# A change to a kernel

A Trainium2 kernel in raw Bass. Each change is traced through the code before it is run; then its result is given, and at the end why.

## The inputs

From the reference program:

~~~python
kernel_name = 'mk_seq_postln_d2_jaxref_r8_f668f7'
~~~

The reference program's inputs, by name, type and shape:

~~~text
L0_attn_inp: float32 [16, 256, 128]
L0_attn_W_in: float32 [128, 512]
L0_attn_conv_w: float32 [4, 1, 256]
L0_attn_conv_b: float32 [256]
L0_attn_W_x: float32 [256, 32]
L0_attn_W_dt: float32 [256, 256]
L0_attn_b_dt: float32 [256]
L0_attn_W_out: float32 [256, 128]
L0_attn_A: float32 [256, 16]
L0_attn_D: float32 [256]
L0_ffn_w_gate: float32 [352, 128]
L0_ffn_w_up: float32 [352, 128]
L0_ffn_w_down: float32 [128, 352]
L1_attn_Wq: float32 [128, 128]
L1_attn_Wk: float32 [128, 128]
L1_attn_Wv: float32 [128, 128]
L1_attn_Wo: float32 [128, 128]
L1_attn_lambda_q1: float32 [8]
L1_attn_lambda_k1: float32 [8]
L1_attn_lambda_q2: float32 [8]
L1_attn_lambda_k2: float32 [8]
L1_attn_ln_w: float32 [16]
L1_attn_ln_b: float32 [16]
L1_ffn_k0: bool [256, 512]
L1_ffn_k1: bool [512, 512]
L1_ffn_k2: bool [512, 128]
L1_ffn_s0: float32 []
L1_ffn_s1: float32 []
L1_ffn_s2: float32 []
~~~

## The kernel

This version passes the check below. Parts that the changes do not touch are left out, as marked.

~~~python
import math
from contextlib import ExitStack
import concourse.bass as bass
from concourse import mybir
ALU = mybir.AluOpType
ACT = mybir.ActivationFunctionType
AX = mybir.AxisListType
F32 = mybir.dt.float32
BF16 = mybir.dt.bfloat16
I32 = mybir.dt.int32
U8 = mybir.dt.uint8
P = 128
BATCH, SEQ, DM = 16, 256, 128
TILES = BATCH * SEQ // P
GT = 4
GTOK = GT * P
# ... lines 17 to 20 left out
def layout(sizes):
    at, out = 0, {}
# ... lines 23 to 26 left out
MAMBA_COLS, MAMBA_N = layout([
    ("w_in", 2 * DI), ("w_x3", CH * 96), ("w_dt", CH * DI), ("w_out", CH * DM),
    ("conv_w", CH * TAPS), ("conv_b", CH), ("b_dt", CH), ("skip", CH), ("decay", CH * NS),
])
HID = 352
# ... lines 32 to 38 stand in the diff
STACK, MAX_ROW = 72, 96
KB_N = (2 + 4) * 512 + 4 * DM
LAMBDA_INIT = 0.8 - 0.6 * math.exp(-0.3 * 12)
def wait(eng, sem, value):
    if not (isinstance(value, int) and value <= 0):
        eng.wait_ge(sem, value)
def min_group(a, b):
    return min(a, b) if isinstance(a, int) else a
class Ctx:
    pass
def layer_norm_stats(dve, nc, r, stats, mv, veps, chain, base):
    tiles = r.shape[1]
    for j in range(tiles):
        last = nc.vector.bn_stats(stats[:, j, :], r[:, j, :])
# ... lines 53 to 56 left out
        last = nc.vector.bn_aggr(mv[:, j, :], stats[:, j, :])
# ... lines 58 to 61 left out
        last = nc.vector.tensor_scalar(out[:, j, :], r[:, j, :], mv[:, j, 0:1], rstd[:, j:j + 1],
                                       ALU.subtract, ALU.mult)
    last.then_inc(done, 1)
def mamba_phase(nc, k):
# ... lines 66 to 72 left out
    with ctx:
        def sb(name, shape, dt=F32):
            return ctx.enter_context(nc.sbuf_tensor("m_" + name, shape, dt))
        def ps(name, shape, dt=F32):
            return ctx.enter_context(nc.psum_tensor("m_" + name, shape, dt))
        def sem(name):
            return ctx.enter_context(nc.semaphore("m_" + name))
        prm = k.mprm
        def col(name):
            a, b = MAMBA_COLS[name]
            return prm[:, a:b]
        w_in, w_x3, w_dt, w_out = col("w_in"), col("w_x3"), col("w_dt"), col("w_out")
        conv_w, conv_b, b_dt, skip, decay = (col(x) for x in ("conv_w", "conv_b", "b_dt", "skip", "decay"))
        ident = k.ident[:]
# ... lines 87 to 95 left out
        xT = sb("xT", [P, GTOK])
# ... lines 97 to 111 left out
        veps = sb("veps", [P, GT])
        rstd = sb("rstd", [P, GT])
# ... lines 114 to 125 left out
        xT_ready = sem("xT_ready")
# ... lines 127 to 145 left out
        r_ready = sem("r_ready")
        stat_chain = sem("stat_chain")
        rstd_ready = sem("rstd_ready")
        norm_chain = sem("norm_chain")
# ... lines 150 to 196 left out
            def leave(m, p):
                dve.wait_ge(acc_done, UNITS * (m + 1))
                for c in range(CH):
                    nc.vector.tensor_tensor(yg[:, c], yac[c][:], gate[:, p, c], ALU.mult).then_inc(y_step, 1)
            def residual(m):
                dve.wait_ge(out_ready, m + 1)
                nc.vector.scalar_tensor_tensor(
                    out=r[:].rearrange("p a b -> p (a b)"),
                    in0=k.x_all[:, bass.ds(GT * m, GT), :].rearrange("p a b -> p (a b)"), scalar=2.0,
                    in1=pp[0][:], op0=ALU.mult, op1=ALU.add).then_inc(r_ready, 1)
# ... lines 207 to 210 left out
            def normalize(m):
                dve.wait_ge(rstd_ready, m + 1)
                normalize_tiles(nc, k.x_all[:, bass.ds(GT * m, GT), :], r, mv, rstd, norm_chain)
# ... lines 214 to 219 left out
            def body(n, p, scans, pre, post):
                steps = [prepare(n + 1, 1 - p)] if pre else []
                steps += [finish(n - 1, 1 - p)] if post else []
                for i in range(UNITS):
                    if scans:
                        scan(n, i, p)
                        if i:
                            times_c(n, i - 1, isinstance(n, int) and n == 0 and i - 1 < RH)
                    for st in steps:
                        if i in st:
                            st[i]()
                if scans:
                    times_c(n, UNITS - 1, False)
# ... lines 233 to 366 left out
            def mm(out, lhsT, rhs, start=True, stop=True):
                return nc.tensor.matmul(out, lhsT, rhs, start=start, stop=stop)
# ... lines 369 to 460 left out
def ffn_phase(nc, k):
# ... lines 462 to 466 left out
    with ctx:
        def sb(name, shape, dt=F32):
            return ctx.enter_context(nc.sbuf_tensor("f_" + name, shape, dt))
        def ps(name, shape, dt=F32):
            return ctx.enter_context(nc.psum_tensor("f_" + name, shape, dt))
        def sem(name):
            return ctx.enter_context(nc.semaphore("f_" + name))
# ... lines 474 to 495 left out
        veps = sb("veps", [P, GT])
        rstd = sb("rstd", [P, GT])
# ... lines 498 to 504 left out
        x_turned = sem("x_turned")
# ... lines 506 to 512 left out
        r_ready = sem("r_ready")
        stat_chain = sem("stat_chain")
        rstd_ready = sem("rstd_ready")
        norm_chain = sem("norm_chain")
        def blocks(eng, body, first=-1):
# ... lines 518 to 523 left out
        def has(n, lag):
            return not isinstance(n, int) or 0 <= n + lag < GROUPS
# ... lines 526 to 556 left out
        def _(sp):
            sp.dma_start(wts[:], k.fprm_dram).then_inc(k.fprm_loaded, 16)
            sp.dma_start(k.aprm[:], k.aprm_dram).then_inc(k.aprm_loaded, 16)
            sp.dma_start(k.kb[:], k.kbits_dram).then_inc(k.kbits_loaded, 16)
            sp.dma_start(k.scl[:], k.scl_dram).then_inc(k.kbits_loaded, 16)
            zeros, ones = (k.fill_dram[i:i + 1].unsqueeze(1) for i in range(2))
            n, w = MAX_ROW - STACK, 2 * HEADS * SEQ
            k.const_loads = 0
            for dst, src in [(t[STACK:MAX_ROW], zeros.broadcast_to([n, ATT_RING, w])) for t in (k.qs, k.ks)] + [
                    (k.ks[MAX_ROW:MAX_ROW + 3], ones.broadcast_to([3, ATT_RING, w]))]:
                sp.dma_start(dst.rearrange("p r m t -> p r (m t)"), src).then_inc(k.const_loaded, 16)
# ... lines 568 to 574 stand in the diff
            def x_blocks(m):
                return k.x_all[:, bass.ds(GT * m, GT), :].rearrange("p a (b e) -> p (a b) e", e=QB)
            quant_front(dve, qx, x_blocks(0), 0)
# ... lines 578 to 619 left out
            def body(n):
                if has(n, 1):
                    quant_middle(pool, qx, n + 1)
                if has(n, 0):
                    quant_middle(pool, qh, n)
                if has(n, -1):
                    pool.wait_ge(stat_chain, 3 * (n - 1) + 3)
                    nc.gpsimd.tensor_tensor(rstd[:], veps[:], k.neg_half[:, 0:GT], ALU.pow).then_inc(rstd_ready, 1)
# ... lines 628 to 658 left out
        def _(pe):
# ... lines 660 to 672 left out
            def body(n):
# ... lines 674 to 702 left out
                if has(n, 1):
# ... lines 704 to 708 left out
                    last.then_inc(x_turned, 1)
            blocks(pe, body)
def attention_phase(nc, k):
    NH, HD, MAPS, VW = HEADS, 8, 2 * HEADS, 16
    TS = SEQ // P
# ... lines 714 to 721 stand in the diff
        def sb(name, shape, dt=F32):
            return ctx.enter_context(nc.sbuf_tensor("a_" + name, shape, dt))
        def ps(name, shape, dt=F32):
            return ctx.enter_context(nc.psum_tensor("a_" + name, shape, dt))
        def sem(name):
            return ctx.enter_context(nc.semaphore("a_" + name))
        prm, qs, ks = k.aprm, k.qs, k.ks
        vx = k.vx
        def col(name):
            a, b = ATT_COLS[name]
            return prm[:, a:b]
# ... lines 733 to 742 stand in the diff
        rc = sb("rc", [P, TS, 2 * P])
        rs = sb("rs", [P, TS, 2 * P])
        rot = sb("rot", [P, TS, 2 * P])
        qkT = sb("qkT", [P, 2 * SEQ])
        part = sb("part", [P, 3, 2, SEQ], BF16)
        res = sb("res", [P, 2 * SEQ])
        nm = sb("nm", [P, TS, MAPS])
# ... lines 750 to 762 stand in the diff
        r = sb("r", [P, TS, P])
        stats = sb("stats", [P, TS, 6])
        mv = sb("mv", [P, TS, 2])
        veps = sb("veps", [P, TS])
        rstd = sb("rstd", [P, TS])
        s1 = [ps(f"s1{i}", [P, 2, SEQ]) for i in range(2)]
        s2 = [ps(f"s2{i}", [P, TS, SEQ]) for i in range(2)]
        pv = [ps(f"pv{g}", [P, 2, SEQ]) for g in range(HG)]
# ... lines 771 to 776 stand in the diff
        xT_ready = sem("xT_ready")
        qkv_done = sem("qkv_done")
        qkv_ready = sem("qkv_ready")
        rope = sem("rope")
        v_ready = sem("v_ready")
        qk_turned = sem("qk_turned")
        split_a = sem("split_a")
        split_p = sem("split_p")
        parts_out = sem("parts_out")
        q_in = sem("q_in")
        s1_ready = sem("s1_ready")
        max_ready = sem("max_ready")
        nm_chain = sem("nm_chain")
        nm_turned = sem("nm_turned")
        nmT_ready = sem("nmT_ready")
        nm_in = sem("nm_in")
        s2_ready = sem("s2_ready")
        exp_ready = sem("exp_ready")
# ... lines 795 to 802 stand in the diff
        out_done = sem("out_done")
        r_ready = sem("r_ready")
# ... lines 805 to 817 stand in the diff
        block = ctx.enter_context(nc.Block())
        @block.sync
        def _(sp):
            def body(n, slot):
                m, s = n + 2, (slot + 2) % RING
                if has(n, 2):
# ... lines 824 to 864 stand in the diff
                dve.wait_ge(s1_ready, MAPS * m + i + 1)
                if i == 0:
                    wait(dve, nm_chain, 5 * m)
                nc.vector.tensor_reduce(nm[:, q, 2 * pair:2 * pair + 2], s1[i % 2][:], AX.X, ALU.max,
                                        negate=True).then_inc(max_ready, 1)
            def split_max(n):
                m = n + 1
                b = 5 * m
                dve.wait_ge(max_ready, MAPS * m + MAPS)
                wait(dve, nm_turned, m)
                nc.vector.tensor_copy(nmp[:, :, 0], nm[:]).then_inc(nm_chain, 1)
                dve.wait_ge(nm_chain, b + 1)
                nc.vector.tensor_tensor(nmr[:, 0], nm[:], nmp[:, :, 0], ALU.subtract).then_inc(nm_chain, 1)
                dve.wait_ge(nm_chain, b + 2)
                nc.vector.tensor_copy(nmp[:, :, 1], nmr[:, 0]).then_inc(nm_chain, 1)
                dve.wait_ge(nm_chain, b + 3)
# ... lines 881 to 969 stand in the diff
                    last = nc.gpsimd.tensor_tensor(rc[:, t].rearrange("p (a c) -> p a c", a=2),
                                                   qk[:, t].rearrange("p (a c) -> p a c", a=2),
                                                   cos[:, t].unsqueeze(1).broadcast_to([P, 2, P]), ALU.mult)
                last.then_inc(rope, 1)
                for h in range(2):
                    for t in range(TS):
                        dst = rs[:, t].rearrange("p (a two c) -> p a two c", two=2, c=MAPS)[:, :, h]
                        src = qk[:, t].rearrange("p (a two c) -> p a two c", two=2, c=MAPS)[:, :, 1 - h]
                        fac = sin[:, t].rearrange("p (a two c) -> p a two c", two=2, c=MAPS)[:, :, h]
                        for z in range(2):
                            last = nc.gpsimd.tensor_tensor(dst[:, 4 * z:4 * z + 4], src[:, 4 * z:4 * z + 4], fac, ALU.mult)
# ... lines 981 to 1022 stand in the diff
                for u in range(MAPS):
# ... lines 1024 to 1070 stand in the diff
                return nc.tensor.matmul(out, lhsT, rhs, start=start, stop=stop)
            def scores(n, slot, u):
                i = MAPS * n + u
                wait(pe, exp_ready, i - 1)
                for t in range(TS):
                    last = mm(s2[u % 2][:, t], ks[0:KROWS, slot, u, P * t:P * t + P], qs[0:KROWS, slot, u])
                last.then_inc(s2_ready, 1)
            def maxima(n, slot, i):
                m = n + 1
# ... lines 1080 to 1109 stand in the diff
                for u in range(MAPS):
                    if has(n, 0):
# ... lines 1112 to 1183 stand in the diff
    FC = F // P
    ctx = ExitStack()
    with ctx:
        def sb(name, shape, dt=F32):
            return ctx.enter_context(nc.sbuf_tensor("b_" + name, shape, dt))
        def ps(name, shape, dt=F32):
            return ctx.enter_context(nc.psum_tensor("b_" + name, shape, dt))
        def sem(name):
            return ctx.enter_context(nc.semaphore("b_" + name))
# ... lines 1193 to 1206 left out
        xin = sb("xin", [P, GT, P])
        X, H1, H2 = Split("x", 1, 1, 2), Split("h1", FC, 2, 2), Split("h2", FC, 2, 2)
# ... lines 1209 to 1211 left out
        veps = sb("veps", [P, GT])
        rstd = sb("rstd", [P, GT])
# ... lines 1214 to 1218 left out
        x_ready = sem("x_ready")
        x_turned = sem("x_turned")
        h1_done = sem("h1_done")
        h2_done = sem("h2_done")
        out_done = sem("out_done")
        r_ready = sem("r_ready")
        stat_chain = sem("stat_chain")
        rstd_ready = sem("rstd_ready")
        norm_chain = sem("norm_chain")
# ... lines 1228 to 1238 left out
        def has(n, lag):
            return not isinstance(n, int) or 0 <= n + lag < GROUPS
# ... lines 1241 to 1256 left out
            def body(n, p):
                if has(n, -2):
                    m = n - 2
                    sp.wait_ge(norm_chain, m + 1)
                    sp.dma_start(dst[:, bass.ds(GT * m, GT), :], k.x_all[:, bass.ds(GT * m, GT), :]).then_inc(stored, 16)
# ... lines 1262 to 1314 left out
            def body(n, p):
                for i in range(len(TILES_OF_BLOCK)):
                    if i == 4 and has(n, -2):
                        pool.wait_ge(stat_chain, 3 * (n - 2) + 3)
                        nc.gpsimd.tensor_tensor(rstd[:], veps[:], k.neg_half[:, 0:GT], ALU.pow).then_inc(rstd_ready, 1)
                    tile = late(n, p, i, 0)
                    if tile:
                        s, m, q, c, at = tile
                        pool.wait_ge(s.high_ready, at + 1)
                        wait(pool, s.low_ready, at - s.ring + 1)
                        nc.gpsimd.tensor_tensor(rest_tile(s, c), full_tile(s, c), part_tile(s, q, c, 0),
                                                ALU.subtract).then_inc(s.rest_ready, 1)
# ... lines 1327 to 1351 left out
            def body(n, p):
                for i in range(len(TILES_OF_BLOCK)):
                    tile = late(n, p, i, 2)
                    if tile:
                        middle(tile)
                    tile = late(n, p, i, 0)
                    if tile:
                        high(tile)
# ... lines 1360 to 1364 left out
            def mm(out, lhsT, rhs, start=True, stop=True):
                return nc.tensor.matmul(out, lhsT, rhs, start=start, stop=stop)
# ... lines 1367 to 1415 left out
def build(nc, io, out):
    ctx = ExitStack()
    with ctx:
        k = Ctx()
        def sb(name, shape, dt=F32):
            return ctx.enter_context(nc.sbuf_tensor(name, shape, dt))
        k.x_all = sb("x_all", [P, TILES, DM])
# ... lines 1423 to 1425 left out
        k.neg_half = sb("neg_half", [P, 32])
        k.ident = sb("ident", [P, P])
        k.identb = sb("identb", [P, P], BF16)
        k.parts = nc.dram_tensor("parts", [2, 3, P, SEQ], BF16, kind="Internal").ap()
        k.fprm_dram, k.aprm_dram, k.kbits_dram, k.scl_dram, k.fill_dram, k.vrow_dram = (
            io[n] for n in ("fprm", "aprm", "kbits", "scl", "fill", "vrow"))
        (k.x0_loaded, k.x_loaded, k.mprm_loaded, k.sel_loaded, k.ident_loaded, k.identb_loaded, k.fprm_loaded, k.aprm_loaded,
         k.kbits_loaded, k.const_loaded) = (ctx.enter_context(nc.semaphore(n + "_loaded"))
                            for n in ("x0", "x", "mprm", "sel", "ident", "identb", "fprm", "aprm", "kbits", "const"))
        with nc.Block() as block:
            @block.sync
            def _(sp):
                x = io["x"].rearrange("b (j p) d -> p (b j) d", p=P)
                sp.dma_start(k.x_all[:, 0:GT], x[:, 0:GT]).then_inc(k.x0_loaded, 16)
                sp.dma_start(k.ident[:], io["ident"]).then_inc(k.ident_loaded, 16)
                sp.dma_start(k.mprm[:], io["mprm"]).then_inc(k.mprm_loaded, 16)
                sp.dma_start(k.sel[:], io["sel"]).then_inc(k.sel_loaded, 16)
                sp.dma_start(k.x_all[:, GT:], x[:, GT:]).then_inc(k.x_loaded, 16)
                sp.dma_start(k.identb[:], io["identb"]).then_inc(k.identb_loaded, 16)
        mamba_phase(nc, k)
        k.aprm = sb("aprm", [P, ATT_N])
        k.kb = sb("kb", [P, KB_N], U8)
# ... lines 1448 to 1454 stand in the diff
def kernel(**inputs):
    import numpy as np
    import ml_dtypes
# ... lines 1458 to 1496 left out
    table = {n: np.repeat(f(freqs) * s, 16, axis=1) for n, f, s in (("cos", np.cos, 1), ("sin", np.sin, sign))}
    row = lambda v: np.tile(v.reshape(1, -1), (P, 1))
    ablocks = {
        "wqkv": np.concatenate([by_dim(i[a + "Wq"]), by_dim(i[a + "Wk"]), i[a + "Wv"].T], axis=1),
# ... lines 1501 to 1512 stand in the diff
        "x": np.ascontiguousarray(i["L0_attn_inp"]),
        "mprm": pack(MAMBA_COLS, MAMBA_N, mblocks),
        "sel": sel.reshape(96, 2 * NS, P),
        "ident": np.eye(P, dtype=np.float32),
# ... lines 1517 to 1531 left out
~~~

## The check

Each version is built for the chip and then run in the instruction-level simulator with its race detector on. The run must end, and the outputs must be finite and agree with the reference within bounds. A version can fail by a data race, a semaphore race, a deadlock, NaN or inf, wrong values, a read of memory that it has not written, or a refusal by the build. The simulator fills memory that was never written with NaN and refuses most reads of bytes that still belong to an earlier tile.

## Change 1, to the kernel above

~~~diff
--- before.py
+++ after.py
@@ -32,7 +32,7 @@
 QB = 16
 FFN_N = 2 * 3 * DM + HID
 ATT_COLS, ATT_N = layout([
-    ("wqkv", 3 * DM), ("wo", DM), ("cos", 2 * DM), ("sin", 2 * DM), ("lam", 32), ("lnwb", 32),
+    ("wqkv", 3 * DM), ("wo", DM), ("cos", 2 * DM), ("sin", 2 * DM), ("lam", 32), ("lnwc", 1), ("lnbc", 1),
 ])
 HEADS = 8
 ATT_RING = 3
@@ -568,7 +568,7 @@
                 k.const_loads += 1
             for slot in range(ATT_RING):
                 sp.dma_start(k.vx[:, slot].rearrange("p t h c -> p t (h c)"),
-                             k.vrow_dram.unsqueeze(1).broadcast_to([P, SEQ // P, HEADS * P])).then_inc(k.const_loaded, 16)
+                             k.vrow_dram.unsqueeze(1).broadcast_to([P, SEQ // P, HEADS * 32])).then_inc(k.const_loaded, 16)
                 k.const_loads += 1
         @block.vector
         def _(dve):
@@ -714,8 +714,9 @@
     ROWS, MROW = STACK, MAX_ROW
     KROWS = MROW + 3
     RING = ATT_RING
-    PR = 4
     HG = 2
+    GH = NH // HG
+    GM = MAPS // HG
     LAM0 = LAMBDA_INIT
     ctx = ExitStack()
     with ctx:
@@ -733,10 +734,11 @@
         wqkv, wo = col("wqkv"), col("wo")
         cos = col("cos").rearrange("p (t c) -> p t c", t=TS)
         sin = col("sin").rearrange("p (t c) -> p t c", t=TS)
-        lnw, lnb = col("lnwb")[:, 0:VW], col("lnwb")[:, VW:2 * VW]
         lam4 = sb("lam4", [P, 2, HD])
         lam2 = sb("lam2", [P, 2])
         neg_lam = sb("neg_lam", [P, 1])
+        wo_w = sb("wo_w", [P, DM])
+        lnb = sb("lnb", [P, P])
         xin = sb("xin", [P, TS, P])
         xT = sb("xT", [P, SEQ])
         qkv = sb("qkv", [P, RING, TS, 3 * P])
@@ -750,13 +752,15 @@
         nmr = sb("nmr", [P, 2, TS, MAPS])
         nmp = sb("nmp", [P, TS, 8, MAPS], BF16)
         nmT = sb("nmT", [3 * MAPS, SEQ], BF16)
-        pT = sb("pT", [P, PR, 2, TS, SEQ])
+        pT = sb("pT", [P, NH, 2, TS, SEQ])
         pvT = sb("pvT", [P, HG, 2 * SEQ])
-        rec = sb("rec", [P, TS, MAPS])
-        av = sb("av", [P, TS, MAPS, VW])
+        rec = sb("rec", [P, HG, TS * GM])
+        av = sb("av", [P, TS, HG, 2, GH * VW])
         o = sb("o", [P, TS * NH, VW])
         osq = sb("osq", [P, TS * NH, VW])
         ms = sb("ms", [P, TS * NH])
+        eps = sb("eps", [P, TS * NH])
+        ms_eps = sb("ms_eps", [P, TS * NH])
         rms = sb("rms", [P, TS * NH])
         on = sb("on", [P, TS, P])
         oT = sb("oT", [P, SEQ])
@@ -771,6 +775,7 @@
         ma = ps("ma", [P, 512])
         mb = ps("mb", [P, 512])
         const_ready = sem("const_ready")
+        eps_ready = sem("eps_ready")
         lam_chain = sem("lam_chain")
         x_ready = sem("x_ready")
         x_turned = sem("x_turned")
@@ -795,8 +800,11 @@
         pv_done = sem("pv_done")
         pv_copied = sem("pv_copied")
         pv_turned = sem("pv_turned")
-        o_chain = sem("o_chain")
-        rms_ready = sem("rms_ready")
+        left = sem("left")
+        o_ready = sem("o_ready")
+        osq_ready = sem("osq_ready")
+        ms_ready = sem("ms_ready")
+        rms_chain = sem("rms_chain")
         on_ready = sem("on_ready")
         o_turned = sem("o_turned")
         oT_ready = sem("oT_ready")
@@ -805,13 +813,14 @@
         stat_chain = sem("stat_chain")
         rstd_ready = sem("rstd_ready")
         norm_chain = sem("norm_chain")
+        FIRST, LAST = 3, BATCH - 5
         def blocks(eng, body):
-            for n in range(-3, 1):
+            for n in range(-4, FIRST):
                 body(n, n % RING)
-            with eng.Fori(0, (BATCH - 4) // RING) as i:
+            with eng.Fori(0, (LAST + 1 - FIRST) // RING) as i:
                 for d in range(RING):
-                    body(RING * i + d + 1, (d + 1) % RING)
-            for n in range(BATCH - 3, BATCH + 1):
+                    body(RING * i + d + FIRST, (d + FIRST) % RING)
+            for n in range(LAST + 1, BATCH + 3):
                 body(n, n % RING)
         def has(n, lag):
             return not isinstance(n, int) or 0 <= n + lag < BATCH
@@ -824,41 +833,38 @@
                     sp.wait_ge(split_p, 2 * m + 2)
                     for i in range(2):
                         sp.dma_start(k.parts[i].rearrange("a p t -> p a t"), part[:, :, i, :]).then_inc(parts_out, 16)
+                    sp.wait_ge(parts_out, 32 * m + 32)
+                    q3 = k.parts[0].rearrange("a (d m) t -> (a d) (m t)", m=MAPS)
+                    k3 = k.parts[1].rearrange("a (d m) t -> d a (m t)", m=MAPS)
+                    sp.dma_start(qs[0:ROWS, s].rearrange("r m t -> r (m t)"),
+                                 q3.unsqueeze(1).broadcast_to([3 * HD, 3, MAPS * SEQ])).then_inc(q_in, 16)
+                    for a in range(3):
+                        sp.dma_start(ks[24 * a:24 * a + 24, s].rearrange("r m t -> r (m t)"), k3).then_inc(q_in, 16)
                 if has(n, 1):
                     sp.wait_ge(nmT_ready, n + 2)
                     for a in range(3):
                         sp.dma_start(qs[MROW + a:MROW + a + 1, (slot + 1) % RING],
                                      nmT[MAPS * a:MAPS * a + MAPS, :]).then_inc(nm_in, 16)
-                if has(n, 2):
-                    sp.wait_ge(parts_out, 32 * m + 32)
-                    q3 = k.parts[0].rearrange("a (d m) t -> a d (m t)", m=MAPS)
-                    k3 = k.parts[1].rearrange("a (d m) t -> (a d) (m t)", m=MAPS)
-                    for a in range(3):
-                        sp.dma_start(qs[24 * a:24 * a + 24, s].rearrange("r m t -> r (m t)"),
-                                     q3[a:a + 1].broadcast_to([3, HD, MAPS * SEQ])).then_inc(q_in, 16)
-                    sp.dma_start(ks[0:ROWS, s].rearrange("r m t -> r (m t)"),
-                                 k3.unsqueeze(0).broadcast_to([3, 3 * HD, MAPS * SEQ])).then_inc(q_in, 16)
             blocks(sp, body)
         @block.vector
         def _(dve):
             nc.vector.memset(nmp[:], 0.0).then_inc(const_ready, 1)
+            nc.vector.memset(lnb[:], 1.0 - LAM0).then_inc(const_ready, 1)
             dve.wait_ge(k.aprm_loaded, 16)
             lam = col("lam").rearrange("p (a d) -> p a d", a=4)
             nc.vector.tensor_tensor(lam4[:], lam[:, 0:4:2, :], lam[:, 1:4:2, :], ALU.mult).then_inc(lam_chain, 1)
             dve.wait_ge(lam_chain, 1)
             nc.vector.tensor_reduce(lam2[:], lam4[:], AX.X, ALU.add).then_inc(lam_chain, 1)
+            nc.vector.tensor_scalar(wo_w[:], wo, col("lnwc"), 1.0 - LAM0, ALU.mult, ALU.mult).then_inc(const_ready, 1)
+            dve.wait_ge(const_ready, 2)
+            nc.vector.tensor_scalar(lnb[:], lnb[:], col("lnbc"), None, ALU.mult).then_inc(const_ready, 1)
             dve.wait_ge(lam_chain, 3)
             nc.vector.scalar_tensor_tensor(out=neg_lam[:], in0=lam2[:, 0:1], scalar=-1.0, in1=lam2[:, 1:2],
                                            op0=ALU.mult, op1=ALU.add).then_inc(lam_chain, 1)
             dve.wait_ge(lam_chain, 4)
             nc.vector.tensor_scalar(neg_lam[:], neg_lam[:], -LAM0, None, ALU.add).then_inc(lam_chain, 1)
-            nc.vector.tensor_scalar(col("lnwb"), col("lnwb"), 1.0 - LAM0, None, ALU.mult).then_inc(lam_chain, 1)
-            dve.wait_ge(lam_chain, 6)
-            dve.wait_ge(const_ready, 1)
-            def copy_x(n):
-                wait(dve, x_turned, n + 3)
-                nc.vector.tensor_scalar(xin[:], k.x_all[:, bass.ds(TS * (n + 3), TS), :], 1.0, None,
-                                        ALU.mult).then_inc(x_ready, 1)
+            dve.wait_ge(lam_chain, 5)
+            dve.wait_ge(const_ready, 4)
             def row_max(n, i):
                 m = n + 1
                 q, pair = divmod(i, MAPS // 2)
@@ -881,89 +887,73 @@
                 nc.vector.tensor_tensor(nmr[:, 1], nmr[:, 0], nmp[:, :, 1], ALU.subtract).then_inc(nm_chain, 1)
                 dve.wait_ge(nm_chain, b + 4)
                 nc.vector.tensor_copy(nmp[:, :, 2], nmr[:, 1]).then_inc(nm_chain, 1)
-            def leave(n):
-                m = n - 1
-                b = 10 * m
-                dve.wait_ge(pv_turned, HG * m + HG)
-                src = [s1[q][:].rearrange("p e t -> p (e t)").rearrange("p (a b) -> p a b", a=MAPS) for q in range(TS)]
-                for q in range(TS):
-                    nc.vector.reciprocal(rec[:, q], src[q][:, :, VW]).then_inc(o_chain, 1)
-                for q in range(TS):
-                    dve.wait_ge(o_chain, b + q + 1)
-                    nc.vector.tensor_tensor(av[:, q], src[q][:, :, 0:VW], rec[:, q].unsqueeze(2).broadcast_to([P, MAPS, VW]),
-                                            ALU.mult).then_inc(o_chain, 1)
-            def o_step(n, step):
-                m = n - 1
-                b = 10 * m
-                pairs = av[:].rearrange("p q (g two h) v -> p (q g) two (h v)", g=HG, two=2)
-                o4 = o[:].rearrange("p (a h) v -> p a (h v)", h=4)
-                dve.wait_ge(o_chain, b + step - 1)
-                if step == 5:
-                    nc.vector.scalar_tensor_tensor(out=o4, in0=pairs[:, :, 1], scalar=neg_lam[:, 0:1], in1=pairs[:, :, 0],
-                                                   op0=ALU.mult, op1=ALU.add).then_inc(o_chain, 1)
-                elif step == 6:
-                    nc.vector.tensor_tensor(osq[:], o[:], o[:], ALU.mult).then_inc(o_chain, 1)
-                elif step == 7:
-                    nc.vector.tensor_reduce(ms[:], osq[:], AX.X, ALU.add).then_inc(o_chain, 1)
-                elif step == 8:
-                    nc.vector.tensor_scalar(ms[:], ms[:], 1.0 / VW, 1e-8, ALU.mult, ALU.add).then_inc(o_chain, 1)
-                elif step == 9:
-                    dve.wait_ge(rms_ready, m + 1)
-                    nc.vector.tensor_tensor(osq[:], o[:], rms[:].unsqueeze(2).broadcast_to([P, TS * NH, VW]),
-                                            ALU.mult).then_inc(o_chain, 1)
-                elif step == 10:
-                    wv = lnw.unsqueeze(1).broadcast_to([P, TS * NH, VW])
-                    nc.vector.tensor_tensor(o[:], osq[:], wv, ALU.mult).then_inc(o_chain, 1)
-            def o_last(n):
-                m = n - 1
-                dve.wait_ge(o_chain, 10 * m + 10)
+            def leave(m, g):
+                dve.wait_ge(pv_turned, HG * m + g + 1)
+                src = pv[g][:].rearrange("p e t -> p (e t)").rearrange("p (a b) -> p a b", b=32)
+                nc.vector.reciprocal(rec[:, g], src[:, :, VW]).then_inc(left, 1)
+                dve.wait_ge(left, 4 * m + 2 * g + 1)
+                nc.vector.tensor_tensor(av[:, :, g].rearrange("p q e (j v) -> p q (e j) v", v=VW),
+                                        src[:, :, 0:VW].rearrange("p (q a) v -> p q a v", q=TS),
+                                        rec[:, g].rearrange("p (q a) -> p q a", q=TS).unsqueeze(3).broadcast_to(
+                                            [P, TS, GM, VW]), ALU.mult).then_inc(left, 1)
+            def difference(m):
+                dve.wait_ge(left, 4 * m + 4)
+                wait(dve, osq_ready, m)
+                pairs = av[:].rearrange("p q g e v -> p (q g) e v")
+                nc.vector.scalar_tensor_tensor(out=o[:].rearrange("p (a j) v -> p a (j v)", j=GH), in0=pairs[:, :, 1],
+                                               scalar=neg_lam[:, 0:1], in1=pairs[:, :, 0],
+                                               op0=ALU.mult, op1=ALU.add).then_inc(o_ready, 1)
+            def mean_square(m):
+                dve.wait_ge(osq_ready, m + 1)
+                wait(dve, rms_chain, 2 * m)
+                nc.vector.tensor_reduce(ms[:], osq[:], AX.X, ALU.add).then_inc(ms_ready, 1)
+            def head_norm(m):
+                dve.wait_ge(rms_chain, 2 * m + 2)
                 wait(dve, o_turned, m)
                 nc.vector.tensor_tensor(on[:].rearrange("p q (h v) -> p (q h) v", v=VW), o[:],
-                                        lnb.unsqueeze(1).broadcast_to([P, TS * NH, VW]), ALU.add).then_inc(on_ready, 1)
-            def residual(n):
-                m = n - 1
+                                        rms[:].unsqueeze(2).broadcast_to([P, TS * NH, VW]), ALU.mult).then_inc(on_ready, 1)
+            def residual(m):
+                wait(dve, norm_chain, m)
                 dve.wait_ge(out_done, m + 1)
                 nc.vector.tensor_tensor(r[:], k.x_all[:, bass.ds(TS * m, TS), :],
                                         ma[:, 0:SEQ].rearrange("p (a b) -> p a b", a=TS), ALU.add).then_inc(r_ready, 1)
                 dve.wait_ge(r_ready, m + 1)
                 layer_norm_stats(dve, nc, r, stats, mv, veps, stat_chain, 3 * m)
                 nc.vector.tensor_scalar(veps[:], mv[:, :, 1], LN_EPS, None, ALU.add).then_inc(stat_chain, 1)
-            def normalize(n):
-                m = n - 1
+            def normalize(m):
                 dve.wait_ge(rstd_ready, m + 1)
                 normalize_tiles(nc, k.x_all[:, bass.ds(TS * m, TS), :], r, mv, rstd, norm_chain)
             def body(n, slot):
-                if has(n, 3):
-                    copy_x(n)
-                if has(n, -1):
-                    leave(n)
                 for i in range(MAPS):
                     if has(n, 1):
                         row_max(n, i)
-                    if has(n, -1):
-                        if 2 <= i <= 5:
-                            o_step(n, i + 3)
-                        if i == 9:
-                            o_step(n, 9)
-                        if i == 10:
-                            o_step(n, 10)
-                        if i == 11:
-                            o_last(n)
+                    if i == 3 and has(n, -2):
+                        head_norm(n - 2)
+                    if i == 8 and has(n, -3):
+                        normalize(n - 3)
                 if has(n, 1):
                     split_max(n)
                 if has(n, -1):
-                    residual(n)
-                    normalize(n)
+                    leave(n - 1, 1)
+                    difference(n - 1)
+                if has(n, 0):
+                    leave(n, 0)
+                if has(n, -2):
+                    residual(n - 2)
+                if has(n, -1):
+                    mean_square(n - 1)
             blocks(dve, body)
             dve.wait_ge(norm_chain, BATCH)
         @block.gpsimd
         def _(pool):
+            nc.gpsimd.memset(eps[:], 1e-8).then_inc(eps_ready, 1)
+            pool.wait_ge(eps_ready, 1)
             pool.wait_ge(k.const_loaded, 16 * k.const_loads)
             pool.wait_ge(k.aprm_loaded, 16)
-            def rotate(n, slot):
-                m = n + 2
+            def copy_x(m):
+                nc.gpsimd.tensor_copy(xin[:], k.x_all[:, bass.ds(TS * m, TS), :]).then_inc(x_ready, 1)
+            def rotate(m, s):
                 b = 4 * m
-                s = (slot + 2) % RING
                 qk = qkv[:, s, :, 0:2 * P]
                 pool.wait_ge(qkv_ready, 2 * m + 2)
                 for t in range(TS):
@@ -981,42 +971,52 @@
                     last.then_inc(rope, 1)
                 pool.wait_ge(rope, b + 3)
                 wait(pool, qk_turned, m)
-                wait(pool, pv_done, NH * (m - 2))
                 nc.gpsimd.tensor_tensor(rot[:], rc[:], rs[:], ALU.add).then_inc(rope, 1)
+            def values(m, s):
                 for t in range(TS):
-                    v = qkv[:, s, t, 2 * P:3 * P].rearrange("p (g h v) -> p g h v", g=HG, v=VW)
-                    for h in range(4):
-                        last = nc.gpsimd.tensor_copy(
-                            vx[:, s, t].rearrange("p (g h) c -> p g h c", g=HG)[:, :, h, 32 * h:32 * h + VW], v[:, :, h])
+                    last = nc.gpsimd.tensor_copy(vx[:, s, t, :, 0:VW],
+                                                 qkv[:, s, t, 2 * P:3 * P].rearrange("p (h v) -> p h v", v=VW))
                 last.then_inc(v_ready, 1)
-            def residual_parts(n):
-                m = n + 2
+            def residual_high(m):
                 pool.wait_ge(split_a, 3 * m + 2)
                 nc.gpsimd.tensor_tensor(res[:], qkT[:], part[:, 0].rearrange("p a t -> p (a t)"),
                                         ALU.subtract).then_inc(split_p, 1)
+            def residual_middle(m):
                 pool.wait_ge(split_a, 3 * m + 3)
                 pool.wait_ge(split_p, 2 * m + 1)
+                wait(pool, pv_done, HG * (m - 2))
+                wait(pool, x_turned, min_group(m + 2, BATCH))
                 nc.gpsimd.tensor_tensor(part[:, 2].rearrange("p a t -> p (a t)"), res[:],
                                         part[:, 1].rearrange("p a t -> p (a t)"), ALU.subtract).then_inc(split_p, 1)
             def body(n, slot):
+                if has(n, -3):
+                    pool.wait_ge(stat_chain, 3 * (n - 3) + 3)
+                    nc.gpsimd.tensor_tensor(rstd[:], veps[:], k.neg_half[:, 0:TS], ALU.pow).then_inc(rstd_ready, 1)
                 if has(n, 2):
-                    rotate(n, slot)
+                    residual_high(n + 2)
+                if has(n, 2):
+                    residual_middle(n + 2)
+                    values(n + 2, (slot + 2) % RING)
+                elif has(n, 4):
+                    wait(pool, x_turned, n + 4)
+                if has(n, 4):
+                    copy_x(n + 4)
+                if has(n, 3):
+                    rotate(n + 3, slot)
                 if has(n, -1):
                     m = n - 1
-                    pool.wait_ge(o_chain, 10 * m + 8)
-                    nc.gpsimd.tensor_tensor(rms[:], ms[:], k.neg_half[:, 0:TS * NH], ALU.pow).then_inc(rms_ready, 1)
-                if has(n, 2):
-                    residual_parts(n)
-                if has(n, -1):
-                    pool.wait_ge(stat_chain, 3 * (n - 1) + 3)
-                    nc.gpsimd.tensor_tensor(rstd[:], veps[:], k.neg_half[:, 0:TS], ALU.pow).then_inc(rstd_ready, 1)
+                    pool.wait_ge(ms_ready, m + 1)
+                    nc.gpsimd.tensor_tensor(ms_eps[:], ms[:], eps[:], ALU.add).then_inc(rms_chain, 1)
+                    pool.wait_ge(rms_chain, 2 * m + 1)
+                    wait(pool, on_ready, m)
+                    nc.gpsimd.tensor_tensor(rms[:], ms_eps[:], k.neg_half[:, 0:TS * NH], ALU.pow).then_inc(rms_chain, 1)
             blocks(pool, body)
         @block.scalar
         def _(act):
             act.wait_ge(lam_chain, 2)
             nc.scalar.activation(lam2[:], lam2[:], ACT.Exp).then_inc(lam_chain, 1)
             def copy_sums(m, g):
-                act.wait_ge(pv_done, NH * m + 4 * g + 4)
+                act.wait_ge(pv_done, HG * m + g + 1)
                 wait(act, pv_turned, HG * (m - 1) + g + 1)
                 nc.scalar.activation(pvT[:, g], pv[g][:].rearrange("p e t -> p (e t)"), ACT.Copy).then_inc(pv_copied, 1)
             def body(n, slot):
@@ -1024,47 +1024,53 @@
                     if has(n, 0):
                         i = MAPS * n + u
                         act.wait_ge(s2_ready, i + 1)
-                        wait(act, pv_done, NH * n + u // 2 - PR + 1)
-                        nc.scalar.activation(pT[:, u // 2 % PR, u % 2], s2[u % 2][:], ACT.Exp, scale=float(HD) ** -0.25).then_inc(exp_ready, 1)
-                    if u == 0 and has(n, -1):
+                        if u % GM == 0:
+                            wait(act, pv_done, HG * (n - 1) + u // GM + 1)
+                        nc.scalar.activation(pT[:, u // 2, u % 2], s2[u % 2][:], ACT.Exp, scale=float(HD) ** -0.25).then_inc(exp_ready, 1)
+                    if u == 2 and has(n, -1):
                         copy_sums(n - 1, 1)
-                    if u == 11 and has(n, 0):
-                        copy_sums(n, 0)
-                    if u == 3 and has(n, 3):
+                    if u == 3 and has(n, 2):
+                        m = n + 2
+                        act.wait_ge(qk_turned, m + 1)
+                        wait(act, parts_out, 32 * m)
+                        wait(act, split_p, 2 * m)
+                        nc.scalar.activation(qkT[:], mb[:], ACT.Copy).then_inc(split_a, 1)
+                        nc.scalar.activation(part[:, 0].rearrange("p a t -> p (a t)"), mb[:], ACT.Copy).then_inc(split_a, 1)
+                    if u == 5 and has(n, 2):
+                        act.wait_ge(split_p, 2 * (n + 2) + 1)
+                        nc.scalar.activation(part[:, 1].rearrange("p a t -> p (a t)"), res[:], ACT.Copy).then_inc(split_a, 1)
+                    if u == 5 and has(n, 3):
                         act.wait_ge(x_turned, n + 4)
                         wait(act, qkv_done, 2 * (n + 3))
                         nc.scalar.activation(xT[:], ma[:, 0:SEQ], ACT.Copy).then_inc(xT_ready, 1)
-                    if u == 5 and has(n, 3):
+                    if u == 7 and has(n, 3):
                         m = n + 3
                         for t in range(TS):
                             act.wait_ge(qkv_done, 2 * m + t + 1)
                             wait(act, v_ready, m - 2)
                             nc.scalar.activation(qkv[:, slot, t], (mb, ma)[t][:, 0:3 * P], ACT.Copy).then_inc(qkv_ready, 1)
-                    if u == 8 and has(n, 2):
-                        m = n + 2
-                        b = 3 * m
-                        act.wait_ge(qk_turned, m + 1)
-                        wait(act, parts_out, 32 * m)
-                        wait(act, split_p, 2 * m)
-                        nc.scalar.activation(qkT[:], mb[:], ACT.Copy).then_inc(split_a, 1)
-                        nc.scalar.activation(part[:, 0].rearrange("p a t -> p (a t)"), mb[:], ACT.Copy).then_inc(split_a, 1)
-                    if u == 10 and has(n, 2):
-                        act.wait_ge(split_p, 2 * (n + 2) + 1)
-                        nc.scalar.activation(part[:, 1].rearrange("p a t -> p (a t)"), res[:], ACT.Copy).then_inc(split_a, 1)
-                    if u == 12 and has(n, -1):
-                        act.wait_ge(o_turned, n)
+                    if u == 9 and has(n, -2):
+                        act.wait_ge(o_turned, n - 1)
+                        wait(act, out_done, n - 2)
                         nc.scalar.activation(oT[:], mb[:, 0:SEQ], ACT.Copy).then_inc(oT_ready, 1)
+                    if u == 10 and has(n, 0):
+                        copy_sums(n, 0)
                     if u == 13 and has(n, 1):
                         m = n + 1
                         act.wait_ge(nm_turned, m + 1)
                         wait(act, nm_in, 48 * m)
                         nc.scalar.activation(nmT[:], ma[:].bitcast(BF16)[0:3 * MAPS, 0:SEQ], ACT.Copy).then_inc(nmT_ready, 1)
+                    if u == 14 and has(n, -1):
+                        m = n - 1
+                        act.wait_ge(o_ready, m + 1)
+                        wait(act, ms_ready, m)
+                        nc.scalar.activation(osq[:], o[:], ACT.Square, scale=VW ** -0.5).then_inc(osq_ready, 1)
             blocks(act, body)
         @block.tensor
         def _(pe):
             ident = k.ident[:]
             pe.wait_ge(k.identb_loaded, 16)
-            pe.wait_ge(const_ready, 1)
+            pe.wait_ge(const_ready, 4)
             pe.wait_ge(k.const_loaded, 16 * k.const_loads)
             pe.wait_ge(k.aprm_loaded, 16)
             def mm(out, lhsT, rhs, start=True, stop=True):
@@ -1080,30 +1086,26 @@
                 s = (slot + 1) % RING
                 q, pair = divmod(i, MAPS // 2)
                 wait(pe, max_ready, MAPS * m + i - 1)
-                if i < 2:
-                    wait(pe, o_chain, 10 * (n - 1) + 3 + i)
                 for e in range(2):
                     c = 2 * pair + e
                     last = mm(s1[i % 2][:, e], qs[0:ROWS, s, c, P * q:P * q + P], ks[0:ROWS, s, c])
                 last.then_inc(s1_ready, 1)
-            def weighted(n, slot, h, tiles=range(TS)):
-                g = h // 4
-                pe.wait_ge(exp_ready, MAPS * n + 2 * h + 2)
-                if h == 0:
-                    pe.wait_ge(v_ready, n + 1)
-                if h % 4 == 0:
-                    wait(pe, pv_copied, HG * (n - 1) + g + 1)
-                for t in tiles:
-                    last = mm(pv[g][:], vx[:, slot, t, h], pT[:, h % PR, :, t],
-                              h % 4 == 0 and t == 0, h % 4 == 3 and t == TS - 1)
-                if t == TS - 1:
-                    last.then_inc(pv_done, 1)
+            def weighted(m, s, g):
+                pe.wait_ge(exp_ready, MAPS * m + GM * (g + 1))
+                if g == 0:
+                    pe.wait_ge(v_ready, m + 1)
+                wait(pe, left, 4 * (m - 1) + 2 * g + 2)
+                for t in range(TS):
+                    for j in range(GH):
+                        last = mm(pv[g][32 * j:32 * j + 32], vx[:, s, t, GH * g + j], pT[:, GH * g + j, :, t],
+                                  t == 0, t == TS - 1)
+                last.then_inc(pv_done, 1)
             def turn_sums(m, g):
                 pe.wait_ge(pv_copied, HG * m + g + 1)
+                dst = pv[g][:].rearrange("p e t -> p (e t)")
                 for q in range(TS):
-                    dst = s1[q][:].rearrange("p e t -> p (e t)")
                     for e in range(2):
-                        at = 2 * P * g + P * e
+                        at = SEQ * q + P * e
                         last = nc.tensor.transpose(dst[:, at:at + P], pvT[:, g, SEQ * e + P * q:SEQ * e + P * q + P], ident)
                 last.then_inc(pv_turned, 1)
             def body(n, slot):
@@ -1112,72 +1114,65 @@
                         if u == 0:
                             pe.wait_ge(nm_in, 48 * (n + 1))
                         scores(n, slot, u)
-                    if u == 0 and has(n, -1):
-                        weighted(n - 1, (slot - 1) % RING, NH - 1)
+                    if has(n, 1) and u < MAPS // 2:
+                        if u == 0:
+                            pe.wait_ge(q_in, 64 * (n + 2))
+                        maxima(n, slot, 2 * u)
+                        maxima(n, slot, 2 * u + 1)
                     if u == 1 and has(n, -1):
-                        turn_sums(n - 1, 1)
-                    if has(n, 1) and 3 <= u < 3 + MAPS // 2:
-                        if u == 3:
-                            pe.wait_ge(q_in, 64 * (n + 2))
-                        maxima(n, slot, 2 * (u - 3))
-                        maxima(n, slot, 2 * (u - 3) + 1)
-                    if has(n, 0) and 3 <= u < 11:
-                        weighted(n, slot, (u - 3) // 2, [(u - 3) % 2])
-                    elif has(n, 0) and u >= 11 and u % 2:
-                        weighted(n, slot, (u - 3) // 2)
-                    if u == 13 and has(n, 0):
-                        wait(pe, max_ready, min_group(MAPS * (n + 2), MAPS * BATCH))
-                        turn_sums(n, 0)
-                    if u == 2 and has(n, 3):
-                        m = n + 3
-                        pe.wait_ge(x_ready, m + 1)
-                        wait(pe, nmT_ready, n + 1)
-                        wait(pe, r_ready, n - 1)
-                        wait(pe, qkv_ready, 2 * m)
-                        for t in range(TS):
-                            last = nc.tensor.transpose(ma[:, P * t:P * t + P], xin[:, t], ident)
-                        last.then_inc(x_turned, 1)
-                    if u == 4 and has(n, 3):
-                        m = n + 3
-                        pe.wait_ge(xT_ready, m + 1)
-                        wait(pe, oT_ready, n - 1)
-                        wait(pe, split_a, 3 * n + 5)
-                        for t in range(TS):
-                            mm((mb, ma)[t][:, 0:3 * P], xT[:, P * t:P * t + P], wqkv).then_inc(qkv_done, 1)
-                    if u == 7 and has(n, 2):
+                        weighted(n - 1, (slot - 1) % RING, 1)
+                    if u == 2 and has(n, 2):
                         m = n + 2
                         pe.wait_ge(rope, 4 * m + 4)
-                        wait(pe, qkv_ready, min_group(2 * (n + 4), 2 * BATCH))
-                        wait(pe, oT_ready, n - 1)
+                        wait(pe, oT_ready, min_group(n - 2, BATCH))
                         for a in range(2):
                             for t in range(TS):
                                 at = SEQ * a + P * t
                                 last = nc.tensor.transpose(mb[:, at:at + P], rot[:, t, P * a:P * a + P], ident)
                         last.then_inc(qk_turned, 1)
-                    if u == 11 and has(n, -1):
-                        m = n - 1
-                        pe.wait_ge(on_ready, m + 1)
+                    if u == 3 and has(n, -1):
+                        turn_sums(n - 1, 1)
+                    if u == 4 and has(n, 3):
+                        m = n + 3
+                        pe.wait_ge(x_ready, m + 1)
+                        wait(pe, r_ready, n - 2)
+                        for t in range(TS):
+                            last = nc.tensor.transpose(ma[:, P * t:P * t + P], xin[:, t], ident)
+                        last.then_inc(x_turned, 1)
+                    if u == 6 and has(n, 3):
+                        m = n + 3
+                        pe.wait_ge(xT_ready, m + 1)
+                        wait(pe, split_a, 3 * (n + 2) + 2)
+                        for t in range(TS):
+                            mm((mb, ma)[t][:, 0:3 * P], xT[:, P * t:P * t + P], wqkv).then_inc(qkv_done, 1)
+                    if u == 8 and has(n, -2):
+                        pe.wait_ge(on_ready, n - 1)
+                        wait(pe, qkv_ready, min_group(2 * (n + 4), 2 * BATCH))
                         wait(pe, split_a, min_group(3 * (n + 2) + 2, 3 * BATCH))
                         for t in range(TS):
                             last = nc.tensor.transpose(mb[:, P * t:P * t + P], on[:, t], ident)
                         last.then_inc(o_turned, 1)
+                    if u == 9 and has(n, 0):
+                        weighted(n, slot, 0)
+                    if u == 11 and has(n, 0):
+                        turn_sums(n, 0)
                     if u == 12 and has(n, 1):
-                        m = n + 1
-                        pe.wait_ge(nm_chain, 5 * m + 5)
+                        pe.wait_ge(nm_chain, 5 * (n + 1) + 5)
                         wait(pe, qkv_ready, min_group(2 * (n + 4), 2 * BATCH))
-                        wait(pe, r_ready, n - 1)
+                        wait(pe, r_ready, n - 2)
                         mt = ma[:].bitcast(BF16)
                         for t in range(TS):
                             last = nc.tensor.transpose(mt[:, P * t:P * t + P],
                                                        nmp[:, t].rearrange("p a m -> p (a m)"), k.identb[:])
                         last.then_inc(nm_turned, 1)
-                if has(n, -1):
-                    m = n - 1
-                    pe.wait_ge(oT_ready, m + 1)
-                    wait(pe, nmT_ready, min_group(n + 2, BATCH))
-                    for t in range(TS):
-                        last = mm(ma[:, P * t:P * t + P], oT[:, P * t:P * t + P], wo)
-                    last.then_inc(out_done, 1)
+                    if u == 14 and has(n, -2):
+                        pe.wait_ge(oT_ready, n - 1)
+                        wait(pe, nmT_ready, min_group(n + 2, BATCH))
+                        wait(pe, r_ready, n - 2)
+                        for t in range(TS):
+                            mm(ma[:, P * t:P * t + P], lnb[:], wo, True, False)
+                            last = mm(ma[:, P * t:P * t + P], oT[:, P * t:P * t + P], wo_w[:], False, True)
+                        last.then_inc(out_done, 1)
             blocks(pe, body)
 def mlp_phase(nc, k, out):
     F = 512
@@ -1448,7 +1443,7 @@
         k.scl = sb("scl", [P, 3])
         k.qs = sb("qs", [P, ATT_RING, 2 * HEADS, SEQ], BF16)
         k.ks = sb("ks", [P, ATT_RING, 2 * HEADS, SEQ], BF16)
-        k.vx = sb("vx", [P, ATT_RING, SEQ // P, HEADS, P])
+        k.vx = sb("vx", [P, ATT_RING, SEQ // P, HEADS, 32])
         ffn_phase(nc, k)
         attention_phase(nc, k)
         mlp_phase(nc, k, out)
@@ -1501,12 +1496,11 @@
         "wo": i[a + "Wo"].T,
         "cos": chunks(table["cos"]), "sin": chunks(table["sin"]),
         "lam": row(np.concatenate([i[a + n] for n in ("lambda_q1", "lambda_k1", "lambda_q2", "lambda_k2")])),
-        "lnwb": row(np.concatenate([i[a + "ln_w"], i[a + "ln_b"]])),
+        "lnwc": np.tile(i[a + "ln_w"], HEADS).reshape(DM, 1), "lnbc": np.tile(i[a + "ln_b"], HEADS).reshape(DM, 1),
     }
-    vrow = np.zeros((1, HEADS, P), np.float32)
-    for h in range(HEADS):
-        vrow[0, h, 32 * (h % 4) + 16] = 1
-    vrow = vrow.reshape(1, HEADS * P)
+    vrow = np.zeros((1, HEADS, 32), np.float32)
+    vrow[0, :, 16] = 1
+    vrow = vrow.reshape(1, HEADS * 32)
     f = "L1_ffn_"
     k0, k1, k2 = (i[f + n] for n in ("k0", "k1", "k2"))
     arrays = {
~~~

### Trace

1. Hunks in order.
- `ATT_COLS`: `lnwb` (32) becomes two one-column blocks.
- `vx`: 128 columns per head becomes 32. The constant load shrinks with it.
- Constants: `PR` goes; `GH`=4 and `GM`=8 arrive.
- Buffers: new `wo_w`, `lnb`, `eps`, `ms_eps`; `pT` holds 8 heads; `rec` and `av` are re-laid.
- Semaphores: `o_chain` and `rms_ready` go; `eps_ready`, `left`, `o_ready`, `osq_ready`, `ms_ready`, `rms_chain` arrive.
- `blocks`: n runs -4..2, then the loop over 3..11, then 12..18.
- SP: q/k row order and DMA order.
- DVE: head tail split over bodies n to n+3.
- Pool: `copy_x`, `values`, split residuals.
- ACT: slots moved, `Square` added.
- PE: `weighted` in column tiles, sums turned inside `pv`, `lnb` folded into the output projection.
- Host: `lnwc`, `lnbc`, `vrow`.

2. Space. `pT` grows from 16 to 32 KiB per partition. `vx` shrinks from 24 KiB to 3·2·8·32·4 = 6 KiB. `wo_w` and `lnb` add 1 KiB, and the rest is small. The net is about 1 KiB less. PSUM stays at eight banks.

3. Loop bounds. `(11+1-3)//3` = 3 trips cover n = 3..11 with slot d = n%3. Lags -3 and +4 give 0..15, so a symbolic `has` being true is right. Body 18 does `normalize(15)`, which meets `norm_chain, BATCH`.

4. Setup counts. `lam_chain`: 1, 2, Exp 3, 4, 5; the wait is 5. `const_ready`: `nmp`, `lnb`, `wo_w`, scaled `lnb` = 4. Could `const_ready, 2` pass on `nmp` plus `wo_w`? All three come from the VectorE queue, strict FIFO per the Trainium skill's PSUM page, so the first two increments are the memsets. `wo_w` reads `aprm` after `aprm_loaded`. `eps` is waited on before use.

5. q/k rows. The q row is 3(8a+d)+b with part a, dim d. The k row is 24a+3d+b with part b, dim d. Each pair of parts meets once per d, and 72 rows match. `(a d)` merges: 8·4096 = 128·256. The 2-D to 3-D DMA form is like the former `[3, HD, ...]` source. Increments stay 4·16 = 64.

6. Does SP overwrite `k.parts` while the earlier `q_in` DMAs read it, or mix their counts? At body n, m=n+2, SP waits `split_p 2m+2`. That needs `split_a`, which needs `qk_turned m+1`, from PE u=2. PE waited for `q_in 64*(n+2)` at u=0, so item n+1 has landed in full. For n=13 the clamp on `x_turned` does not matter, since the `qk_turned` path holds. Slot reuse: `pv_done, HG*(m-2)` = 2n means `weighted(n-1,1)` is done, after all readers of item m-3. The same line guards `vx` in `values`.

7. `weighted`. Output `pv[g][32*j:32*j+32]`, lhsT [128,32], rhs [128,2,256]: 512 columns, one bank. Does t==0 of j=1 clear j=0's bits? The skill's PSUM page clears per bank × 32-partition quadrant, so each j is its own region. Starts 0/32/64/96 are legal column tiles on the TensorE page. All 128 partitions are written; column 16 is one and 17..31 zero from `vrow`, so `pvT` is complete.

8. `pv` handshake. Order is (n-1,1) then (n,0) on PE, ACT and DVE alike, so `pv_done`, `pv_copied`, `pv_turned` = 2m+g+1 agree. `left` gains two per group; `weighted` waits `4*(m-1)+2*g+2`, the end of the earlier `leave`. `pT` heads 0-3 are rewritten after `pv_done 2(n-1)+1`, heads 4-7 after 2(n-1)+2. Both match their readers.

9. Layout. The transpose puts (q,e,j,c) at 256q+128e+32j+c. `leave` views (q, 8, 32), and `av` takes (e j) with strides 64 and 16. `difference` computes e1·neg_lam + e0, with heads in order 4g+j. The patterns of the multiply in `leave` have three free dimensions as written, and `leave` has one PSUM tensor input.

10. Arithmetic. `Square` at scale 0.25 summed over 16 is the mean; 1e-8 is added, then the power. The weight and 1-LAM0 move into `wo_w` rows. `lnb` as stationary gives the sum over k of the bias times `wo` for every token. Each t finishes its start/accumulate pair before the next start in `ma`, so the bank-wide clear hurts nothing.

11. Tail buffers. `o` is rewritten after `head_norm(m-1)` in VectorE order and `osq_ready m`. `osq` waits `ms_ready m`; `ms` waits `rms_chain 2m`; `rms` waits `on_ready m`; `on` waits `o_turned m`; `oT` waits `out_done`; `r` waits `norm_chain m`. `rstd` is rewritten after a `stat_chain` count that follows the former `normalize`.

12. Bank `mb`. u=2 waits `oT_ready n-2`, the turn of body n-1. While that is nonpositive, `rope 4m+4` implies the earlier qkv copies. u=6 waits `split_a 3(n+2)+2`, both copies out. u=8 waits `qkv_ready` and `split_a`, clamped to 32 and 48.

13. Bank `ma`. The x-turn lost its `nmT_ready` wait. At n=2 `r_ready 0` does nothing. Could it overwrite body 1's nm turn before ACT copies it? PE at u=0 waits `nm_in 48*3`, issued after SP saw `nmT_ready 3`. The lost `qkv_ready` wait at n=-2 is covered by the `rope` wait at u=2. u=14 waits `nmT_ready` and `r_ready n-2`.

14. `copy_x(n+4)` rewrites `xin`: `residual_middle` waited `x_turned n+4`. For n=-3 the `elif` waits 1. Good.

15. `qkv` slot: `v_ready m-2` means `values(m-3)` is done, after `rotate(m-3)` on Pool. `rot` waits `qk_turned m`, reached at u=2 of the same body.

16. Cycles. Body n: PE u=2 needs `rotate(n+2)` of Pool body n-1. That body ends on `ms_ready`, from VectorE body n-1, which needs ACT u=14 and PE u=14 of body n-1. ACT u=14 needs `difference`, fed by PE u=3. In body n ACT u=3 needs PE u=2, ACT u=5 PE u=4, ACT u=7 PE u=6, PE u=8 ACT u=7, ACT u=9 PE u=8, PE u=11 ACT u=10, PE u=14 ACT u=13. Scores lead by one, so none closes a loop. VectorE at i=3 and i=8 waits on Pool body n-1's end and body n's first instruction; neither needs PE body n. First trips: `copy_x(0)` at -4, turn at -3, `qk` turn at -2, maxima at -1.

17. Weighing. No fault was found. The riskiest new access is `pv[g]` reused for sums, their transposes and the next sums, closed by `pv_copied` and `wait(pe, left, 4 * (m - 1) + 2 * g + 2)`. What remains is a builder refusal of the column tile at 96, which the legal starts speak against. The forecast is a pass.

Verdict before the run: it passes the check (chance of passing: 86 in 100).

### Result

The version passed the check. It also gave the right result on a Trainium2 chip.

## Why change 1 passed

A near version failed with a data race:

~~~text
RaceCondition: Single-core race (core 0)
WRITE(a_r) without proper synchronization with prior op READ(a_r) which is DVE instruction #1647, but this WRITE is only synchronized with DVE instructions through #1646.
Prior Instruction I-6177 : DVE TensorScalarPtr wait:S[a_rstd_ready]>=15 out=[dt.float32@x_all_set+3584:[[4096, 128], [1, 128]]] in=[dt.float32@a_r_set:[[256, 128], [1, 128]], dt.float32@a_mv_set:[[4, 128], [1, 1]], dt.float32@a_rstd_set:[[2, 128], [1, 1]]] op0=AluOpType.subtract reverse0=False op1=AluOpType.mult reverse1=False apply_transpose=False is_tensor_scalar_addr=False is_scalar_tensor_tensor=False is_tensor_tensor_scan=False negate_second_output=False 
[cut]
~~~

From that version to this one:

~~~diff
--- before.py
+++ after.py
@@ -914,4 +914,5 @@
                                         rms[:].unsqueeze(2).broadcast_to([P, TS * NH, VW]), ALU.mult).then_inc(on_ready, 1)
             def residual(m):
+                wait(dve, norm_chain, m)
                 dve.wait_ge(out_done, m + 1)
                 nc.vector.tensor_tensor(r[:], k.x_all[:, bass.ds(TS * m, TS), :],
~~~

The tightest place is `r` on VectorE. In body n `normalize(n - 3)` reads `r` at i == 8, and `residual(n - 2)` later rewrites it. `wait(dve, norm_chain, m)` holds the rewrite until the count m that `normalize(m - 1)` raises.

The near version lacks only that line. Its message names the read: the wait `a_rstd_ready>=15` and `x_all_set+3584` (tile 28 = 2·14) make it tile 0 of `normalize(14)`. The cut message does not print the writer; it is likely the `r` write of `residual(15)`, in body 17.

In bodies that run `split_max` or `leave`, their waits on `nm_chain` or `left` count VectorE work issued after `normalize`, so they order its reads too. In body 17 `has(n, 1)`, `has(n, 0)` and `has(n, -1)` are false. `out_done` then reaches back likely through `on_ready` to `head_norm(15)`, the VectorE instruction just before, which fits "through #1646" against #1647.

The message supplies the deciding rule: program order on VectorE does not order a write after an earlier read; a wait or an explicit drain must cover it. The VectorE skill page gives the matching caution only for read-after-write. The near version on a chip: not run.

The trace in hindsight. The forecast was right. Step 11 decided it with "`r` waits `norm_chain m`", the line the near version lacks; it did not show that body 17 has no other ordering, since `split_max` and `leave` are absent there. The recounted numbers hold: 3 loop trips, 64 `q_in` per item, 4 `left` per item and eight PSUM banks. One reason in step 11 is false: it has `o` rewritten after `head_norm(m-1)` "in VectorE order", and by the message's rule that order does not hold a write behind an earlier read. The cover is in body m+1, where the waits on `left` in `leave(m, 1)` and `difference(m)` count VectorE work issued after `head_norm(m - 1)`. Step 17 ranked the reuse of `pv` as riskiest and left a doubt about the column tile at 96; the build and the chip run settle that doubt. The `stat_chain` and `norm_chain` counts of step 11 rest in part on left-out lines (53 to 56 and 58 to 61).

To carry over. When stages of a pipelined body share a one-copy buffer on VectorE, check the write after the earlier read for an explicit wait in the draining last trips, where the self-waits of neighbouring stages drop out.
